# A change to a kernel

A Trainium2 kernel in raw Bass. Each change is traced through the code before it is run; then its result is given, and at the end why.

## The inputs

The reference program's inputs, by name, type and shape:

~~~text
x: float32 [32, 32, 512]
itok_B_0_23: int32 [32]
itok_B_0_2: int32 [32]
L0_cond_W: float32 [512, 512]
L0_cond_b: float32 [512]
L0_cond_lora_As: float32 [32, 512, 16]
L0_cond_lora_Bs: float32 [32, 16, 512]
L0_attn_Wq: float32 [512, 512]
L0_attn_Wk: float32 [512, 128]
L0_attn_Wv: float32 [512, 128]
L0_attn_Wo: float32 [512, 512]
L0_attn_cos: float32 [512, 16]
L0_attn_sin: float32 [512, 16]
L0_cond2_W: float32 [512, 512]
L0_cond2_lora_A: float32 [5, 512, 32]
L0_cond2_lora_B_w: float32 [512, 32]
L0_ffn_router_w: float32 [4, 512]
L0_ffn_A: float32 [4, 16, 512]
L0_ffn_B: float32 [4, 512, 16]
~~~

## The kernel

This version passes the check below. Parts that the changes do not touch are left out, as marked.

~~~python
from contextlib import ExitStack
import numpy as np
import concourse.bass as bass
from concourse import mybir
F32 = mybir.dt.float32
F32R = mybir.dt.float32r
I32 = mybir.dt.int32
ALU = mybir.AluOpType
ACT = mybir.ActivationFunctionType
AX = mybir.AxisListType
P = 128
B, T, D = 32, 32, 512
KT = D // P
G = 4
SEQ = B // G
TOK = SEQ * T
TT = TOK // P
HD, NG, PH = 16, 8, 4
R1, R2 = 16, 32
SLOTS, LABELS = 32, 5
E, R = 4, 16
EW = E * R + E
PAIRS = SEQ // 2
NEG = -3.0e38
STEPS = 9
POOL_SLOTS, ACT_SLOTS = 3, 2
C_ID, C_SEL, C_CAUSAL, C_KG, C_SLOT, C_LABEL, C_TRI, C_SIGN, C_N = 0, 128, 384, 416, 420, 428, 432, 464, 465
M_CS, M_BIAS, M_SMALL = 0, 2 * T, 2 * T + KT
M_N = M_SMALL + C_N - C_CAUSAL
W_RAT, W_BW, W_A2T, W_BT, W_N = 0, KT * EW, KT * EW + KT * P, KT * EW + KT * P + 2 * D, KT * EW + KT * P + 3 * D
def rope_rows():
    p = np.arange(P)
    return HD * (NG // 2 * (p // 64) + p % 32 // 8) + 8 * (p // 32 % 2) + p % 8
# ... lines 34 to 49 left out
def program(nc, xt, xn, idt, wt, wq, wkv, wo, w2, mix_in, small_in, lA, lB, consts, out):
    ctx = ExitStack()
    with ctx:
        def sb(name, shape, dt=F32):
            return ctx.enter_context(nc.sbuf_tensor(name, shape, dt))
        def sem(name):
            return ctx.enter_context(nc.semaphore(name))
        K = sb("K", [P, C_CAUSAL])
# ... lines 58 to 61 left out
        WT = [sb(f"WT{i}", [P, KT, D], F32R) for i in "hl"]
        Wqn = sb("Wqn", [P, KT, D])
        Wq = [sb(f"Wq{i}", [P, KT, PH, P], F32R) for i in "hl"]
        Wkv = [sb(f"Wkv{i}", [P, KT, 2, P], F32R) for i in "hl"]
        Won = Wqn
        Wo = [sb(f"Wo{i}", [P, PH, D], F32R) for i in "hl"]
        BT = [sb("BTh", [P, D], F32R),
              sb("BTl", [P, D], F32R)]
        RL = sb("RL", [P, LABELS, KT, EW])
        RS = sb("RS", [P, SEQ, KT, EW])
# ... lines 72 to 93 left out
        PT = sb("PT", [P, 2, 4, P])
        RTT = PT[0:EW].rearrange("p i s n -> p (i s n)")[:, 0:D]
# ... lines 96 to 99 left out
        RAT = early[:, W_RAT:W_BW].rearrange("p (c n) -> p c n", c=KT)
# ... lines 101 to 103 left out
        x1T = sb("x1T", [P, TT, KT, P])
        Wkvn = x1T[:].rearrange("p t (k n) m -> p (t k) n m", n=2)
        still = sb("still", [P, P])
        mid = sb("mid", [P, TT, EW])
# ... lines 108 to 117 left out
        bank = [ctx.enter_context(nc.psum_tensor(f"bank{i}", [P, 512], F32)) for i in range(8)]
        FR, SMALL, SC, YB, ZB, XB = bank[0:2], bank[2], bank[3:5], bank[5], bank[6], bank[7]
        d_ids, d_K, d_mix, d_kv, d_o, d_w2, d_small, d_bt, d_xres, d_rs, d_slot_pool, d_slot_act = map(
            sem, "d_ids d_K d_mix d_kv d_o d_w2 d_small d_bt d_xres d_rs d_slot_pool d_slot_act".split())
        d_W = [sem(f"d_W{k}") for k in range(KT)]
        d_q = [sem(f"d_q{k}") for k in range(2)]
# ... lines 124 to 126 left out
        RTT_ps, RTT_sb, C4_ps, C4_sb, RL_ps, RL_sb, BT_h, zeroed, signed, blank = map(
            sem, "RTT_ps RTT_sb C4_ps C4_sb RL_ps RL_sb BT_h zeroed signed blank".split())
        WT_h, WT_l, Wq_h, Wq_l, Wkv_h, Wkv_l, Wo_h, Wo_l, BT_l, xT_h, xT_l, yT_h, yT_l, cT_l = map(
            sem, "WT_h WT_l Wq_h Wq_l Wkv_h Wkv_l Wo_h Wo_l BT_l xT_h xT_l yT_h yT_l cT_l".split())
        h_ps, h_sb, y_half, y_ps, q_ps, q_sb, kv_ps, kv_sb, kx_sb, k_sin, q_sin, k_cos, q_cos = map(
            sem, "h_ps h_sb y_half y_ps q_ps q_sb kv_ps kv_sb kx_sb k_sin q_sin k_cos q_cos".split())
# ... lines 133 to 140 left out
        COS, SIN = mix[:, M_CS:M_CS + T], mix[:, M_CS + T:M_CS + 2 * T]
        bias = mix[:, M_BIAS:M_BIAS + KT]
        def small(col, n):
            return mix[:, M_SMALL + col - C_CAUSAL:M_SMALL + col - C_CAUSAL + n]
        def flat(ap):
            return ap.rearrange("p a b -> p (a b)")
        def load_slots(eng, g, seqs, arrived):
            for s in seqs:
                slot = eng.value_load(ids[0:1, 0, g * SEQ + s:g * SEQ + s + 1], min_val=0, max_val=SLOTS - 1)
                eng.dma_start(A1[g % 2][:, s].rearrange("p r k -> p (r k)"),
                              lA[bass.ds(slot, 1)].rearrange("a p n -> p (a n)")).then_inc(arrived, 16)
                eng.dma_start(B1[g % 2][R1 * s:R1 * (s + 1), :],
                              lB[bass.ds(slot, 1)].rearrange("a r o -> (a r) o")).then_inc(arrived, 16)
        block = ctx.enter_context(nc.Block())
        @block.sync
        def _(sp):
            xf = xn.rearrange("(g t s) u d -> g t (s u) d", g=G, t=TT)
            of = out.rearrange("(g t s) u d -> g t (s u) d", g=G, t=TT)
            def load_x_half(g, h):
                sp.dma_start(xF[g % 2][:, 2 * h:2 * h + 2], xt[g, :, 2 * h:2 * h + 2]).then_inc(d_x[g % 2][h], 16)
            def load_x(g):
                if g >= 2:
                    sp.wait_ge(h_ps, g - 1)
                    sp.wait_ge(xT_l, 2 * (g - 1))
                for h in range(2):
                    load_x_half(g, h)
            def load_labels(g):
                if g:
                    sp.wait_ge(mid_ps, TT * g)
                else:
                    sp.wait_ge(RL_sb, KT)
                    sp.wait_ge(BT_l, 1)
                for s in range(SEQ):
                    label = sp.value_load(ids[0:1, 1, g * SEQ + s:g * SEQ + s + 1], min_val=0, max_val=LABELS - 1)
                    sp.dma_start(RS[:, s].rearrange("p k n -> p (k n)"),
                                 RL[:, bass.ds(label, 1)].rearrange("p a k n -> p (a k n)")).then_inc(d_rs, 16)
            def load_xres(g):
                if g:
                    sp.wait_ge(x1_sb, TT * g)
                for t in range(TT):
                    sp.dma_start(xres[:, t, :], xf[g, t]).then_inc(d_xres, 16)
            def next_slots(g):
                if g >= 2:
                    sp.wait_ge(h_ps, g - 1)
                    sp.wait_ge(y_ps, 2 * (g - 1))
                load_slots(sp, g, range(SEQ), d_slot[g % 2])
            def load_w(k):
                sp.dma_start(Wn[:, k], wt[k]).then_inc(d_W[k], 16)
            def load_ids():
                sp.dma_start(ids[:], idt).then_inc(d_ids, 16)
            def load_wq(i):
                sp.dma_start(Wqn[:, 2 * i:2 * i + 2], wq[:, 2 * i:2 * i + 2]).then_inc(d_q[i], 16)
            def load_constants():
                sp.dma_start(K[:], consts[:, 0:C_CAUSAL]).then_inc(d_K, 16)
            def load_mix():
                sp.dma_start(mix[:], mix_in).then_inc(d_mix, 16)
            def first_slots():
                sp.wait_ge(d_ids, 16)
                load_slots(sp, 0, range(POOL_SLOTS + ACT_SLOTS, SEQ), d_slot[0])
            def load_wkv():
                sp.dma_start(Wkvn, wkv).then_inc(d_kv, 16)
            def load_w2():
                sp.wait_ge(WT_l, KT)
                sp.dma_start(W2[:], w2).then_inc(d_w2, 16)
            def load_small():
                sp.dma_start(early[:, 0:W_BT], small_in[:, 0:W_BT]).then_inc(d_small, 16)
            def load_wo():
                sp.wait_ge(Wq_l, KT)
                sp.dma_start(Won[:], wo).then_inc(d_o, 16)
            def load_b():
                sp.dma_start(Btn, small_in[:, W_BT:W_N]).then_inc(d_bt, 16)
            def store_tile(g, t):
                sp.wait_ge(fin_sb, TT * g + t + 1)
                sp.dma_start(of[g, t], x1[:, g % 2, t, :]).then_inc(d_out[g % 2], 16)
            load_ids()
            load_x_half(0, 0)
            load_x_half(0, 1)
            load_w(3)
            load_mix()
            first_slots()
            load_wkv()
            load_x(1)
            load_small()
            load_w2()
            load_wo()
            load_x(2)
            load_b()
            load_constants()
            next_slots(1)
            load_x(3)
            next_slots(2)
            next_slots(3)
            load_xres(0)
            load_labels(0)
            load_labels(1)
            load_xres(1)
            store_tile(0, 0)
            load_xres(2)
            store_tile(0, 1)
            load_labels(2)
            store_tile(1, 0)
            load_xres(3)
            store_tile(1, 1)
            load_labels(3)
            store_tile(2, 0)
            store_tile(2, 1)
            store_tile(3, 0)
            store_tile(3, 1)
            for i in range(2):
                sp.wait_ge(d_out[i], 16 * TT * G // 2)
        @block.scalar
        def _(act):
            def load_w(k):
                act.dma_start(Wn[:, k], wt[k]).then_inc(d_W[k], 16)
            def load_wq(i):
                act.dma_start(Wqn[:, 2 * i:2 * i + 2], wq[:, 2 * i:2 * i + 2]).then_inc(d_q[i], 16)
            def first_slot(i):
                act.wait_ge(d_ids, 16)
                load_slots(act, 0, [POOL_SLOTS + i], d_slot_act)
            def copy(dst, src):
                return nc.scalar.copy(dst, src)
            def load_exp():
                act.wait_ge(zeroed, 1)
                nc.scalar.activation(gs[:], gr[:], ACT.Exp)
            def x_high(g, h):
                act.wait_ge(d_x[g % 2][h], 16 * (g // 2 + 1))
                if g:
                    act.wait_ge(y_ps, 2 * g)
                copy(flat(xT[0][:, 2 * h:2 * h + 2]), flat(xF[g % 2][:, 2 * h:2 * h + 2])).then_inc(xT_h, 1)
            def w_high(k):
                act.wait_ge(d_W[k], 16)
                copy(WT[0][:, k], Wn[:, k]).then_inc(WT_h, 1)
            def wq_high(c):
                act.wait_ge(d_q[c // 2], 16)
                copy(flat(Wq[0][:, c]), Wqn[:, c]).then_inc(Wq_h, 1)
            def wo_high(h):
                act.wait_ge(d_o, 16)
                copy(Wo[0][:, h], Won[:, h]).then_inc(Wo_h, 1)
            def y_high(g, h):
                if g == 0:
                    act.wait_ge(d_mix, 16)
                act.wait_ge(y_ps, 2 * g + h + 1)
                for c in (2 * h, 2 * h + 1):
                    nc.scalar.activation(yS[0][:, c, :], FR[h][:, (c % 2) * TOK:(c % 2 + 1) * TOK], ACT.Identity,
                                         bias=bias[:, c:c + 1]).then_inc(yT_h, 1)
            def swap(dst, src):
                for r in range(0, P, 32):
                    i = copy(dst[r:r + 32], src[r ^ 32:(r ^ 32) + 32])
                return i
            def q_swap(g, h):
                act.wait_ge(q_ps, 2 * g + h + 1)
                swap(flat(qx[:, 2 * h:2 * h + 2]), FR[h][:]).then_inc(q_sb, 1)
            def kv_copy(g):
                act.wait_ge(kv_ps, g + 1)
                copy(flat(kv[:]), SMALL[:]).then_inc(kv_sb, 1)
            def k_swap(g):
                swap(kx[:], SMALL[:, 0:TOK]).then_inc(kx_sb, 1)
            def v_copy(g):
                act.wait_ge(vs_ps, g + 1)
                copy(Vbd[:].rearrange("p s h n -> p (s h n)"), SMALL[:]).then_inc(vbd_sb, 1)
            def rtt_copy():
                act.wait_ge(RTT_ps, 1)
                copy(RTT, YB[0:EW]).then_inc(RTT_sb, 1)
            def b_high():
                act.wait_ge(d_bt, 16)
                nc.scalar.mul(BT[0][:], Btn, 4.0).then_inc(BT_h, 1)
            def rl_copy(k, src):
                act.wait_ge(RL_ps, k + 1)
                copy(RL[:, :, k], src[:, 0:LABELS * EW].rearrange("p (l n) -> p l n", l=LABELS)).then_inc(RL_sb, 1)
            def exp(g, j):
                act.wait_ge(shifted, PAIRS * g + j + 1)
                nc.scalar.activation(flat(ex[:, j]), flat(sm[:, j % 2]), ACT.Exp, scale=HD ** -0.5).then_inc(exped, 1)
            def pt_copy(g, j, src):
                act.wait_ge(pt_ps, PAIRS * g + j + 1)
                copy(flat(PT[:, j % 2]), src[:]).then_inc(pt_sb, 1)
            def ctx_high(g, r, src):
                act.wait_ge(ctx_ps, 2 * g + r + 1)
                copy(cT[0][:, :, 4 * r:4 * r + 4, :].rearrange("p h s t -> p s h t"),
                     src[:].rearrange("p (s h t) -> p s h t", s=4, h=PH)).then_inc(ctx_sb, 1)
            def x1_cols(g, t, src):
                act.wait_ge(x1T_ps, TT * g + t + 1)
                copy(flat(x1T[:, t]), src[:]).then_inc(x1T_sb, 1)
            def last_cols(half, src):
                act.wait_ge(x1T_ps, TT * G + half)
                copy(flat(x1T[:, 1, 2 * half:2 * half + 2]), src[:, 0:D // 2]).then_inc(x1T_sb, 1)
            def gate_exp(g, ts, n=0):
                act.wait_ge(g_step, STEPS * (g + n) + 4)
                nc.scalar.activation(flat(le[:, ts]), flat(lm[:, ts]), ACT.Exp).then_inc(g_exp, 1)
            def mgT_copy(g, ts, src):
                act.wait_ge(mgT_ps, TT * g + ts.stop)
                copy(mgT[:, ts], src[:, 2 * P:4 * P].rearrange("p (t n) -> p t n", t=TT)[:, ts]).then_inc(mgT_h, ts.stop - ts.start)
            load_w(0)
            load_w(1)
            load_w(2)
            load_exp()
            first_slot(0)
            x_high(0, 0)
            w_high(0)
            first_slot(1)
            w_high(1)
            x_high(0, 1)
            w_high(2)
            load_wq(0)
            w_high(3)
            load_wq(1)
            wq_high(0)
            wq_high(1)
            wq_high(2)
            wq_high(3)
            y_high(0, 0)
            y_high(0, 1)
            x_high(1, 0)
            rtt_copy()
            x_high(1, 1)
            q_swap(0, 0)
            q_swap(0, 1)
            kv_copy(0)
            b_high()
            k_swap(0)
            rl_copy(0, ZB)
            wo_high(0)
            wo_high(1)
            rl_copy(1, YB)
            v_copy(0)
            rl_copy(2, XB)
            exp(0, 0)
            wo_high(2)
            y_high(1, 0)
            y_high(1, 1)
            x_high(2, 0)
            x_high(2, 1)
            rl_copy(3, ZB)
            exp(0, 1)
            exp(0, 2)
            kv_copy(1)
            k_swap(1)
            wo_high(3)
            q_swap(1, 0)
            exp(0, 3)
            pt_copy(0, 0, ZB)
            pt_copy(0, 1, YB)
            q_swap(1, 1)
            pt_copy(0, 2, YB)
            ctx_high(0, 0, ZB)
            pt_copy(0, 3, XB)
            exp(1, 0)
            ctx_high(0, 1, ZB)
            v_copy(1)
            y_high(2, 0)
            exp(1, 1)
            y_high(2, 1)
            x_high(3, 0)
            x_high(3, 1)
            x1_cols(0, 0, XB)
            x1_cols(0, 1, YB)
            pt_copy(1, 0, ZB)
            exp(1, 2)
            pt_copy(1, 1, YB)
            gate_exp(0, slice(0, TT))
            q_swap(2, 0)
            kv_copy(2)
            mgT_copy(0, slice(0, TT), XB)
            k_swap(2)
            ctx_high(1, 0, ZB)
            exp(1, 3)
            q_swap(2, 1)
            pt_copy(1, 2, YB)
            pt_copy(1, 3, XB)
            ctx_high(1, 1, ZB)
            exp(2, 0)
            v_copy(2)
            exp(2, 1)
# ... lines 413 to 428 left out
            pt_copy(2, 3, XB)
            ctx_high(2, 1, ZB)
            exp(3, 0)
            v_copy(3)
            exp(3, 1)
            pt_copy(3, 0, FR[0])
            x1_cols(2, 0, XB)
            x1_cols(2, 1, YB)
            exp(3, 2)
            pt_copy(3, 1, FR[1])
            exp(3, 3)
            ctx_high(3, 0, ZB)
            pt_copy(3, 2, FR[0])
            gate_exp(2, slice(0, TT))
            pt_copy(3, 3, FR[1])
            ctx_high(3, 1, SMALL)
            x1_cols(3, 0, SC[0])
            mgT_copy(2, slice(0, TT), XB)
            gate_exp(3, slice(0, 1))
            last_cols(0, FR[0])
            last_cols(1, FR[1])
            gate_exp(3, slice(1, 2), 1)
            mgT_copy(3, slice(0, 1), SC[0])
            mgT_copy(3, slice(1, 2), SC[1])
        @block.gpsimd
        def _(pool):
            def norm(g, j):
                pool.wait_ge(recip, PAIRS * g + j + 1)
                nc.gpsimd.tensor_tensor(ex[:, j], ex[:, j],
                                        ri[:, j, :, None].broadcast_to((P, 2 * NG, T)), ALU.mult).then_inc(normed, 1)
            def shift(g, j):
                pool.wait_ge(maxed, PAIRS * g + j + 1)
                nc.gpsimd.tensor_tensor(sm[:, j % 2], sm[:, j % 2], mx[:, j, :, None].broadcast_to((P, 2 * NG, T)),
                                        ALU.subtract).then_inc(shifted, 1)
            def k_times_cos(g):
                if g == 0:
                    pool.wait_ge(d_mix, 16)
                pool.wait_ge(kv_sb, g + 1)
                nc.gpsimd.tensor_tensor(qkc[:, PH].rearrange("p (s t) -> p s t", t=T), kv[:, 0].rearrange("p (s t) -> p s t", t=T),
                                        COS[:, None, :].broadcast_to((P, SEQ, T)), ALU.mult).then_inc(k_cos, 1)
            def k_times_sin(g):
                if g == 0:
                    pool.wait_ge(signed, 1)
                pool.wait_ge(kx_sb, g + 1)
                nc.gpsimd.tensor_tensor(qks[:, PH].rearrange("p (s t) -> p s t", t=T), kx[:].rearrange("p (s t) -> p s t", t=T),
                                        sin2[:, None, :].broadcast_to((P, SEQ, T)), ALU.mult).then_inc(k_sin, 1)
            def k_sum(g):
                pool.wait_ge(k_sin, g + 1)
                pool.wait_ge(k_cos, g + 1)
                nc.gpsimd.tensor_tensor(kr[:], qkc[:, PH], qks[:, PH], ALU.add).then_inc(k_rope, 1)
            def q_sum(g, h):
                pool.wait_ge(q_sin, 2 * g + h + 1)
                pool.wait_ge(q_cos, 2 * g + h + 1)
                s = slice(2 * h, 2 * h + 2)
                nc.gpsimd.tensor_tensor(qr[:, :, s, :].rearrange("p s h t -> p h s t"),
                                        qkc[:, s].rearrange("p h (s t) -> p h s t", t=T),
                                        qks[:, s].rearrange("p h (s t) -> p h s t", t=T), ALU.add).then_inc(q_rope, 1)
            def k_blocks(g, r):
                pool.wait_ge(k_rope, g + 1)
                nc.gpsimd.tensor_tensor(Kbd[:, 4 * r:4 * r + 4],
                                        kr[:, 4 * T * r:4 * T * (r + 1)].rearrange("p (s t) -> p s t", t=T)[:, :, None].broadcast_to((P, 4, NG // 2, T)),
                                        small(C_KG, NG // 2)[:, None, :, None].broadcast_to((P, 4, NG // 2, T)), ALU.mult).then_inc(kbd_sb, 1)
            def wkv_high():
                pool.wait_ge(d_kv, 16)
                nc.gpsimd.tensor_copy(Wkv[0][:], Wkvn).then_inc(Wkv_h, 1)
            def wkv_low():
                pool.wait_ge(Wkv_h, 1)
                nc.gpsimd.tensor_tensor(Wkv[1][:], Wkvn, Wkv[0][:].bitcast(F32), ALU.subtract).then_inc(Wkv_l, 1)
            def wo_low(h):
                pool.wait_ge(Wo_h, h + 1)
                nc.gpsimd.tensor_tensor(Wo[1][:, h], Won[:, h], Wo[0][:, h].bitcast(F32), ALU.subtract).then_inc(Wo_l, 1)
            def first_slots():
                pool.wait_ge(d_ids, 16)
                load_slots(pool, 0, range(POOL_SLOTS), d_slot_pool)
            first_slots()
            wkv_high()
            wkv_low()
            q_sum(0, 0)
            k_times_sin(0)
            k_times_cos(0)
            k_sum(0)
            k_blocks(0, 0)
            q_sum(0, 1)
            wo_low(0)
            shift(0, 0)
            wo_low(1)
            wo_low(2)
            k_blocks(0, 1)
            shift(0, 1)
            shift(0, 2)
            norm(0, 0)
            norm(0, 1)
            k_times_cos(1)
            k_times_sin(1)
            norm(0, 2)
            shift(0, 3)
            k_sum(1)
            wo_low(3)
            k_blocks(1, 0)
            q_sum(1, 0)
            norm(0, 3)
            q_sum(1, 1)
            shift(1, 0)
            norm(1, 0)
            k_blocks(1, 1)
            shift(1, 1)
            shift(1, 2)
            norm(1, 1)
            shift(1, 3)
            norm(1, 2)
            q_sum(2, 0)
            norm(1, 3)
            k_times_cos(2)
            k_times_sin(2)
            k_sum(2)
            q_sum(2, 1)
            k_blocks(2, 0)
            shift(2, 0)
            k_blocks(2, 1)
            shift(2, 1)
            norm(2, 0)
            norm(2, 1)
            shift(2, 2)
            shift(2, 3)
            norm(2, 2)
            q_sum(3, 0)
            norm(2, 3)
            k_times_cos(3)
            q_sum(3, 1)
            k_times_sin(3)
            k_sum(3)
            k_blocks(3, 0)
            k_blocks(3, 1)
            shift(3, 0)
            shift(3, 1)
            norm(3, 0)
            norm(3, 1)
            shift(3, 2)
            shift(3, 3)
            norm(3, 2)
            norm(3, 3)
        @block.vector
        def _(dve):
            V = nc.vector
            def x_low(g, h):
                dve.wait_ge(xT_h, 2 * g + h + 1)
                V.tensor_tensor(flat(xT[1][:, 2 * h:2 * h + 2]), flat(xF[g % 2][:, 2 * h:2 * h + 2]),
                                flat(xT[0][:, 2 * h:2 * h + 2].bitcast(F32)), ALU.subtract).then_inc(xT_l, 1)
            def w_low(k):
                dve.wait_ge(WT_h, k + 1)
                V.tensor_tensor(WT[1][:, k], Wn[:, k], WT[0][:, k].bitcast(F32), ALU.subtract).then_inc(WT_l, 1)
            def y_low(g, h):
                dve.wait_ge(yT_h, KT * g + 2 * h + 2)
                for c in (2 * h, 2 * h + 1):
                    V.scalar_tensor_tensor(out=yS[1][:, c], in0=FR[h][:, (c % 2) * TOK:(c % 2 + 1) * TOK], scalar=bias[:, c:c + 1],
                                           in1=yS[0][:, c].bitcast(F32), op0=ALU.add, op1=ALU.subtract).then_inc(yT_l, 1)
            def wq_low(c):
                dve.wait_ge(Wq_h, c + 1)
                V.tensor_tensor(flat(Wq[1][:, c]), Wqn[:, c], flat(Wq[0][:, c].bitcast(F32)), ALU.subtract).then_inc(Wq_l, 1)
            def sine_sign():
                dve.wait_ge(d_mix, 16)
                V.tensor_tensor(sin2[:], SIN, small(C_SIGN, 1).broadcast_to((P, T)), ALU.mult).then_inc(signed, 1)
            def c4_blocks():
                dve.wait_ge(C4_ps, 1)
                V.tensor_tensor(C4, XB[:, None, 0:EW].broadcast_to((P, 4, EW)),
                                small(C_LABEL, 4)[:, :, None].broadcast_to((P, 4, EW)), ALU.mult).then_inc(C4_sb, 1)
            def b_low():
                dve.wait_ge(BT_h, 1)
                V.scalar_tensor_tensor(out=BT[1][:], in0=Btn, scalar=4.0, in1=BT[0][:].bitcast(F32),
                                       op0=ALU.mult, op1=ALU.subtract).then_inc(BT_l, 1)
            def ctx_low(g, r, src):
                dve.wait_ge(ctx_sb, 2 * g + r + 1)
                V.tensor_tensor(cT[1][:, :, 4 * r:4 * r + 4, :].rearrange("p h s t -> p s h t"),
                                src[:].rearrange("p (s h t) -> p s h t", s=4, h=PH),
                                cT[0][:, :, 4 * r:4 * r + 4, :].bitcast(F32).rearrange("p h s t -> p s h t"),
                                ALU.subtract).then_inc(cT_l, 1)
            def adapter_mask(g):
                if g == 0:
                    dve.wait_ge(d_mix, 16)
                dve.wait_ge(h_ps, g + 1)
                V.tensor_tensor(hT[:].rearrange("p (q e t) -> p q e t", e=2, t=T),
                                SMALL[:, 0:2 * T].rearrange("p (e t) -> p e t", e=2)[:, None].broadcast_to((P, SEQ // 2, 2, T)),
                                small(C_SLOT, SEQ).rearrange("p (q e) -> p q e", e=2)[:, :, :, None].broadcast_to((P, SEQ // 2, 2, T)),
                                ALU.mult).then_inc(h_sb, 1)
            def mask(g, j):
                dve.wait_ge(sc_ps, PAIRS * g + j + 1)
                if g or j >= 2:
                    dve.wait_ge(exped, PAIRS * g + j - 1)
                V.tensor_tensor(sm[:, j % 2], SC[j % 2][:].rearrange("p (a s) -> p a s", s=T),
                                small(C_CAUSAL, T)[:, None].broadcast_to((P, 2 * NG, T)), ALU.add).then_inc(masked, 1)
            def top(g, j):
                dve.wait_ge(masked, PAIRS * g + j + 1)
                V.tensor_reduce(mx[:, j], sm[:, j % 2], AX.X, ALU.max).then_inc(maxed, 1)
            def sums(g, j):
                dve.wait_ge(exped, PAIRS * g + j + 1)
                V.tensor_reduce(su[:, j], ex[:, j], AX.X, ALU.add).then_inc(summed, 1)
                dve.wait_ge(summed, PAIRS * g + j + 1)
                V.reciprocal(ri[:, j], su[:, j]).then_inc(recip, 1)
            def q_cosine(g, h):
                s = slice(2 * h, 2 * h + 2)
                dve.wait_ge(q_sb, 2 * g + h + 1)
                if g:
                    dve.wait_ge(q_rope, 2 * g)
                V.tensor_tensor(qkc[:, s].rearrange("p h (s t) -> p (h s) t", t=T), FR[h][:].rearrange("p (a t) -> p a t", t=T),
                                COS[:, None, :].broadcast_to((P, 2 * SEQ, T)), ALU.mult).then_inc(q_cos, 1)
            def q_sine(g, h):
                s = slice(2 * h, 2 * h + 2)
                dve.wait_ge(q_sb, 2 * g + h + 1)
                if g:
                    dve.wait_ge(q_rope, 2 * g)
                else:
                    dve.wait_ge(signed, 1)
                V.tensor_tensor(qks[:, s].rearrange("p h (s t) -> p (h s) t", t=T), qx[:, s].rearrange("p h (s t) -> p (h s) t", t=T),
                                sin2[:, None, :].broadcast_to((P, 2 * SEQ, T)), ALU.mult).then_inc(q_sin, 1)
            def residual(g, t, src):
                dve.wait_ge(wo_ps, TT * g + t + 1)
                dve.wait_ge(d_xres, 16 * (TT * g + TT))
                if g >= 2:
                    dve.wait_ge(d_out[g % 2], 16 * TT * (g // 2))
                V.tensor_tensor(x1[:, g % 2, t], src[:], xres[:, t], ALU.add).then_inc(x1_sb, 1)
            def last_residual(half, src):
                dve.wait_ge(wo_ps, TT * G + half)
                cols = slice(D // 2 * half, D // 2 * (half + 1))
                V.tensor_tensor(x1[:, 1, 1, cols], src[:, 0:D // 2], xres[:, 1, cols], ALU.add).then_inc(x1_sb, 1)
            def gate_step(ins):
                ins.then_inc(g_step, 1)
            def gate_rank(g, ts, src, n=0):
                nt = ts.stop - ts.start
                dve.wait_ge(mid_ps, TT * g + ts.stop)
                V.tensor_copy(mid[:, ts], src[:, 0:2 * P].rearrange("p (t n) -> p t n", t=TT)[:, ts, 0:EW]).then_inc(mid_sb, 1)
                dve.wait_ge(mid_sb, g + n + 1)
                lg = mid[:, ts, E * R:EW]
                of_j, of_e = lg[:, :, None, :].broadcast_to((P, nt, E, E)), lg[:, :, :, None].broadcast_to((P, nt, E, E))
                gate_step(V.tensor_reduce(m1[:, ts], lg, AX.X, ALU.max))
                gate_step(V.tensor_tensor(above[:, ts, :, 0], of_j, of_e, ALU.is_ge))
                gate_step(V.tensor_tensor(above[:, ts, :, 1], of_j, of_e, ALU.is_gt))
                dve.wait_ge(g_step, STEPS * (g + n) + 1)
                gate_step(V.tensor_tensor(lm[:, ts], lg, m1[:, ts, None].broadcast_to((P, nt, E)), ALU.subtract))
                dve.wait_ge(g_step, STEPS * (g + n) + 3)
                gate_step(V.tensor_tensor(above[:, ts], above[:, ts], small(C_TRI, 2 * E * E)[:, None].rearrange(
                    "p a (e c j) -> p a e c j", e=E, c=2).broadcast_to((P, nt, E, 2, E)), ALU.mult))
                dve.wait_ge(g_step, STEPS * (g + n) + 5)
                gate_step(V.tensor_reduce(rk[:, ts], above[:, ts].rearrange("p t e c j -> p t e (c j)"), AX.X, ALU.add))
            def gate_weigh(g, ts, n=0):
                dve.wait_ge(g_step, STEPS * (g + n) + 6)
                dve.wait_ge(g_exp, g + n + 1)
                gate_step(V.scalar_tensor_tensor(out=gw[:, ts], in0=rk[:, ts], scalar=1.5, in1=le[:, ts],
                                                 op0=ALU.is_lt, op1=ALU.mult))
                dve.wait_ge(g_step, STEPS * (g + n) + 7)
                gate_step(V.tensor_reduce(gs[:, ts], gw[:, ts], AX.X, ALU.add))
                dve.wait_ge(g_step, STEPS * (g + n) + 8)
                gate_step(V.reciprocal(gr[:, ts], gs[:, ts]))
            def gate_rows(g, t, n=0):
                dve.wait_ge(g_step, STEPS * (g + n) + 9)
                for i in range(2):
                    V.scalar_tensor_tensor(out=mg[:, t, i].rearrange("p (e r) -> p e r", e=E),
                                           in0=mid[:, t, 0:E * R].rearrange("p (e r) -> p e r", e=E), scalar=gr[:, t:t + 1],
                                           in1=gw[:, t, :, None].broadcast_to((P, E, R)), op0=ALU.mult,
                                           op1=ALU.mult).then_inc(g_mid, 1)
            def mgT_low(g, ts, src):
                dve.wait_ge(mgT_h, TT * g + ts.stop)
                V.tensor_tensor(mgT[E * R:P, ts], src[E * R:P, 2 * P:4 * P].rearrange("p (t n) -> p t n", t=TT)[:, ts],
                                mgT[E * R:P, ts].bitcast(F32), ALU.subtract).then_inc(mgT_l, ts.stop - ts.start)
            def finish(g, t, src):
                dve.wait_ge(dl_ps, TT * g + t + 1)
                V.tensor_tensor(x1[:, g % 2, t], src[:], x1[:, g % 2, t], ALU.add).then_inc(fin_sb, 1)
            V.memset(still[:], 0.0).then_inc(blank, 1)
            V.memset(gr[:], 0.0).then_inc(zeroed, 1)
            x_low(0, 0)
            w_low(0)
            w_low(1)
            x_low(0, 1)
            w_low(2)
            w_low(3)
            sine_sign()
            adapter_mask(0)
            wq_low(0)
            wq_low(1)
            wq_low(2)
            wq_low(3)
            y_low(0, 0)
            y_low(0, 1)
            c4_blocks()
            x_low(1, 0)
            q_cosine(0, 0)
            x_low(1, 1)
            q_sine(0, 0)
            q_sine(0, 1)
            q_cosine(0, 1)
            mask(0, 0)
            top(0, 0)
            b_low()
            adapter_mask(1)
            sums(0, 0)
            mask(0, 1)
            top(0, 1)
            y_low(1, 0)
            y_low(1, 1)
            mask(0, 2)
            top(0, 2)
            sums(0, 1)
            x_low(2, 0)
            sums(0, 2)
            mask(0, 3)
            x_low(2, 1)
            top(0, 3)
            q_cosine(1, 0)
            q_sine(1, 0)
            sums(0, 3)
            q_sine(1, 1)
            q_cosine(1, 1)
            ctx_low(0, 0, ZB)
            mask(1, 0)
            mask(1, 1)
            top(1, 0)
            ctx_low(0, 1, ZB)
            sums(1, 0)
            adapter_mask(2)
            top(1, 1)
            residual(0, 0, XB)
            y_low(2, 0)
            mask(1, 2)
            y_low(2, 1)
            mask(1, 3)
            top(1, 2)
            residual(0, 1, YB)
            x_low(3, 0)
            sums(1, 1)
            gate_rank(0, slice(0, TT), XB)
            gate_weigh(0, slice(0, TT))
            gate_rows(0, 0)
            gate_rows(0, 1)
            top(1, 3)
            sums(1, 2)
            q_cosine(2, 0)
            mgT_low(0, slice(0, TT), XB)
            q_sine(2, 0)
            x_low(3, 1)
            ctx_low(1, 0, ZB)
            sums(1, 3)
            finish(0, 0, XB)
            finish(0, 1, YB)
            q_cosine(2, 1)
            q_sine(2, 1)
            mask(2, 0)
            top(2, 0)
            ctx_low(1, 1, ZB)
            sums(2, 0)
            mask(2, 1)
            top(2, 1)
            residual(1, 0, XB)
            adapter_mask(3)
            mask(2, 2)
            mask(2, 3)
            sums(2, 1)
            top(2, 2)
            top(2, 3)
            residual(1, 1, YB)
            y_low(3, 0)
            y_low(3, 1)
            sums(2, 2)
            gate_rank(1, slice(0, TT), XB)
            gate_weigh(1, slice(0, TT))
            gate_rows(1, 0)
            sums(2, 3)
            gate_rows(1, 1)
            q_cosine(3, 0)
            q_sine(3, 0)
            q_cosine(3, 1)
            q_sine(3, 1)
            mgT_low(1, slice(0, TT), XB)
            finish(1, 0, XB)
            finish(1, 1, YB)
            ctx_low(2, 0, ZB)
# ... lines 803 to 840 left out
        def _(pe):
            def mm(dst, lhsT, rhs, start, stop):
                return nc.tensor.matmul(dst, lhsT, rhs, start=start, stop=stop)
            def mm3(dst, lhsT, rhs, start, stop):
                mm(dst, lhsT[0], rhs[0], start, False)
                mm(dst, lhsT[0], rhs[1], False, False)
                return mm(dst, lhsT[1], rhs[0], False, stop)
            def keep_clock(n, dst):
                pe.wait_ge(blank, 1)
                for _ in range(n):
                    mm(dst[:, 0:P], still[:], still[:], True, True)
            def tr(dst, src, n=P):
                return nc.tensor.transpose(dst, src, ident[0:n, 0:n])
            def adapter_in(g):
                pe.wait_ge(d_slot[g % 2], 16 * 2 * (SEQ * (g // 2 + 1) - (0 if g % 2 else POOL_SLOTS + ACT_SLOTS)))
                if g == 0:
                    pe.wait_ge(d_slot_pool, 16 * 2 * POOL_SLOTS)
                    pe.wait_ge(d_slot_act, 16 * 2 * ACT_SLOTS)
                for h in range(2):
                    pe.wait_ge(d_x[g % 2][h], 16 * (g // 2 + 1))
                w = A1[g % 2][:].rearrange("p s r k -> p (s r) k")
                if g:
                    pe.wait_ge(vbd_sb, g)
                for k in range(KT):
                    for q in range(SEQ // 2):
                        i = mm(SMALL[2 * R1 * q:2 * R1 * (q + 1), 0:2 * T], w[:, 2 * R1 * q:2 * R1 * (q + 1), k],
                               xF[g % 2][:, k, 2 * T * q:2 * T * (q + 1)], k == 0, k == KT - 1)
                i.then_inc(h_ps, 1)
            def y_product(c, k, u, r, first=False):
                nc.tensor.matmul(FR[c // 2][:, (c % 2) * TOK:(c % 2 + 1) * TOK], WT[u][:, k, P * c:P * (c + 1)], xT[r][:, k],
                                 start=first, stop=False, skip_group_check=True)
            def y_first(k):
                pe.wait_ge(WT_h, k + 1)
                pe.wait_ge(xT_h, k // 2 + 1)
                for c in range(KT):
                    y_product(c, k, 0, 0, c % 2 == 0 and k == 0)
            def y_first_low(k):
                pe.wait_ge(xT_l, k // 2 + 1)
                for c in range(KT):
                    y_product(c, k, 0, 1)
                pe.wait_ge(WT_l, k + 1)
                for c in range(KT):
                    y_product(c, k, 1, 0)
            def y_base(g, c):
                pe.wait_ge(xT_l, 2 * (g + 1))
                pe.wait_ge(q_cos, 2 * (g - 1) + c // 2 + 1)
                for k in range(KT):
                    y_product(c, k, 0, 0, c % 2 == 0 and k == 0)
                    y_product(c, k, 0, 1)
                    y_product(c, k, 1, 0)
            def y_adapter(g, h):
                if h:
                    pe.wait_ge(y_half, g + 1)
                else:
                    pe.wait_ge(h_sb, g + 1)
                for n in range(2):
                    for e in ((1, 0) if h else (0, 1)):
                        rows, b = slice(P // 2 * e, P // 2 * (e + 1)), e ^ h
                        i = nc.tensor.matmul(FR[b][:, n * TOK + P * e:n * TOK + P * (e + 1)],
                                             B1[g % 2][rows, P * (2 * b + n):P * (2 * b + n + 1)], hT[rows, P * e:P * (e + 1)],
                                             start=False, stop=True, skip_group_check=True)
                        if h and n:
                            i.then_inc(y_ps, 1)
                if h == 0:
                    i.then_inc(y_half, 1)
            def q_tile(g, q):
                if g == 0:
                    pe.wait_ge(Wq_l, KT)
                pe.wait_ge(yT_l, KT * (g + 1))
                dst = FR[q // 2][:, (q % 2) * TOK:(q % 2 + 1) * TOK]
                for c in range(KT):
                    i = mm3(dst, [w[:, c, q] for w in Wq], [z[:, c] for z in yS], c == 0, c == KT - 1)
                if q % 2:
                    i.then_inc(q_ps, 1)
            def kv_tile(g, n):
                if g == 0:
                    pe.wait_ge(Wkv_l, 1)
                pe.wait_ge(yT_l, KT * (g + 1))
                for c in range(KT):
                    i = mm3(SMALL[:, TOK * n:TOK * (n + 1)], [w[:, c, n] for w in Wkv], [z[:, c] for z in yS], c == 0, c == KT - 1)
                if n:
                    i.then_inc(kv_ps, 1)
            def v_spread(g):
                if g == 0:
                    pe.wait_ge(d_K, 16)
                pe.wait_ge(kx_sb, g + 1)
                for s in range(SEQ):
                    for a in range(4):
                        i = mm(SMALL[T * a:T * (a + 1), 64 * s:64 * (s + 1)], kv[:, 1, T * s:T * (s + 1)],
                               K[:, C_SEL + 64 * a:C_SEL + 64 * (a + 1)], True, True)
                i.then_inc(vs_ps, 1)
            def fold_router():
                pe.wait_ge(d_small, 16)
                pe.wait_ge(d_w2, 16)
                for c in range(KT):
                    i = mm(YB[0:EW], RAT[:, c], W2[:, c], c == 0, c == KT - 1)
                i.then_inc(RTT_ps, 1)
            def fold_label_b():
                for c in range(KT):
                    i = mm(XB[:, 0:EW], Bw4[:, c], RAT[:, c], c == 0, c == KT - 1)
                i.then_inc(C4_ps, 1)
            def fold_labels(k, dst):
                pe.wait_ge(RTT_sb, 1)
                pe.wait_ge(C4_sb, 1)
                pe.wait_ge(d_K, 16)
                if k == 3:
                    pe.wait_ge(RL_sb, 1)
                mm(dst[:, 0:LABELS * EW], RTT[:, P * k:P * (k + 1)], ident[0:EW, None, 0:EW].broadcast_to((EW, LABELS, EW)), True, False)
                mm(dst[:, 0:4 * EW], A2T[:, 0, k], C4.rearrange("p l n -> p (l n)"), False, False)
                mm(dst[:, 4 * EW:LABELS * EW], A2T[:, 1, k], C4[:, 3], False, True).then_inc(RL_ps, 1)
            def scores(g, r):
                pe.wait_ge(q_rope, 2 * g + 2)
                if g or r:
                    pe.wait_ge(masked, PAIRS * g + 2 * r)
                pe.wait_ge(kbd_sb, 2 * g + r + 1)
                for s in range(4):
                    for i in range(2):
                        rows = slice(P // 2 * i, P // 2 * (i + 1))
                        m = mm(SC[i][:, P * s:P * (s + 1)], qr[rows, 4 * r + s].rearrange("p h t -> p (h t)"),
                               Kbd[rows, 4 * r + s].rearrange("p g t -> p (g t)"), True, True)
                        if s == 3:
                            m.then_inc(sc_ps, 1)
            def p_transposes(g, j, dst):
                if g == 0 and j < 2:
                    pe.wait_ge(RL_sb, KT)
                if 0 < g < G - 1 and j >= 2:
                    pe.wait_ge(fin_sb, TT * g)
                pe.wait_ge(normed, PAIRS * g + j + 1)
                for s in range(4):
                    i = tr(dst[:, P * s:P * (s + 1)], flat(ex[:, j])[:, P * s:P * (s + 1)])
                i.then_inc(pt_ps, 1)
            def context(g, r, dst):
                pe.wait_ge(pt_sb, PAIRS * g + 2 * (r + 1))
                pe.wait_ge(vbd_sb, g + 1)
                if r:
                    pe.wait_ge(cT_l, 2 * g + 1)
                for s in range(4):
                    for q in range(NG // 2):
                        half, rows = q // 2, slice(2 * T * (q % 2), 2 * T * (q % 2 + 1))
                        i = mm(dst[2 * HD * q:2 * HD * (q + 1), P * s:P * (s + 1)], Vbd[rows, 4 * r + s, half],
                               PT[rows, half, s], True, True)
                i.then_inc(ctx_ps, 1)
            def project(g, t, half, dst):
                pe.wait_ge(cT_l, 2 * g + t + 1)
                if g == 0:
                    pe.wait_ge(Wo_l, PH)
                for h in (2 * half, 2 * half + 1):
                    i = mm3(dst[:], [c[:, h, 4 * t:4 * t + 4].rearrange("p s t -> p (s t)") for c in cT],
                            [w[:, h] for w in Wo], h == 0, h == PH - 1)
                if half:
                    i.then_inc(wo_ps, 1)
            def project_cols(half, dst):
                pe.wait_ge(cT_l, 2 * G)
                cols = slice(D // 2 * half, D // 2 * (half + 1))
                for h in range(PH):
                    i = mm3(dst[:, 0:D // 2], [c[:, h, SEQ // 2:SEQ].rearrange("p s t -> p (s t)") for c in cT],
                            [w[:, h, cols] for w in Wo], h == 0, h == PH - 1)
                i.then_inc(wo_ps, 1)
            def last_transposes(half, dst):
                pe.wait_ge(x1_sb, TT * G + half)
                for k in range(2):
                    i = tr(dst[:, P * k:P * (k + 1)], x1[:, 1, 1, P * (2 * half + k):P * (2 * half + k + 1)])
                i.then_inc(x1T_ps, 1)
            def x1_transposes(g, t, dst):
                pe.wait_ge(x1_sb, TT * g + t + 1)
                for k in range(KT):
                    i = tr(dst[:, P * k:P * (k + 1)], x1[:, g % 2, t, P * k:P * (k + 1)])
                i.then_inc(x1T_ps, 1)
            def mid_logits(g, t, dst):
                pe.wait_ge(x1T_sb, TT * g + t + 1 + (g == G - 1 and t))
                pe.wait_ge(d_rs, 16 * SEQ * (g + 1))
                for k in range(KT):
                    for s in range(4):
                        i = mm(dst[T * s:T * (s + 1), P * t:P * t + EW], x1T[:, t, k, T * s:T * (s + 1)], RS[:, 4 * t + s, k],
                               k == 0, k == KT - 1)
                i.then_inc(mid_ps, 1)
            def mid_transpose(g, t, dst):
                pe.wait_ge(g_mid, 2 * (TT * g + t + 1))
                tr(dst[:, P * (TT + t):P * (TT + t + 1)], flat(mg[:, t])).then_inc(mgT_ps, 1)
            def delta(g, t, dst, copied=TT):
                pe.wait_ge(mgT_l, TT * g + copied)
                if g == 0:
                    pe.wait_ge(BT_l, 1)
                mm(dst[:], mgT[:, t], BT[0][:], True, False)
                mm(dst[:], mgT[:, t], BT[1][:], False, True).then_inc(dl_ps, 1)
# ... lines 1026 to 1175 left out
def kernel(**inputs):
# ... lines 1177 to 1179 left out
    def tiles(w):
        return w.reshape(KT, P, -1).transpose(1, 0, 2)
# ... lines 1182 to 1184 left out
    bw4 = np.tile(tiles(bw), (1, 1, 4)).reshape(P, -1)
    a2t = np.concatenate([a2[i:i + 4].transpose(0, 2, 1).reshape(4 * R2, D) for i in range(2)], 1)
    bt = np.tile(fB.transpose(0, 2, 1).reshape(E * R, D), (2, 1))
# ... lines 1188 to 1206 left out
    for name, v in laid:
        arrays[name] = np.ascontiguousarray(v)
        args.append(nc.dram_tensor(name, arrays[name].shape, mybir.dt.from_np(arrays[name].dtype), kind="ExternalInput").ap())
    args.append(nc.dram_tensor("out", (B, T, D), F32, kind="ExternalOutput").ap())
# ... lines 1211 to 1214 left out
~~~

## The check

Each version is built for the chip and then run in the instruction-level simulator with its race detector on. The run must end, and the outputs must be finite and agree with the reference within bounds. A version can fail by a data race, a semaphore race, a deadlock, NaN or inf, wrong values, a read of memory that it has not written, or a refusal by the build. The simulator fills memory that was never written with NaN and refuses most reads of bytes that still belong to an earlier tile.

## Change 1, to the kernel above

~~~diff
--- before.py
+++ after.py
@@ -273,6 +273,9 @@
             def wq_high(c):
                 act.wait_ge(d_q[c // 2], 16)
                 copy(flat(Wq[0][:, c]), Wqn[:, c]).then_inc(Wq_h, 1)
+            def wkv_high(i):
+                act.wait_ge(d_kv, 16)
+                copy(Wkv[0][:, 2 * i:2 * i + 2], Wkvn[:, 2 * i:2 * i + 2]).then_inc(Wkv_h, 1)
             def wo_high(h):
                 act.wait_ge(d_o, 16)
                 copy(Wo[0][:, h], Won[:, h]).then_inc(Wo_h, 1)
@@ -347,6 +350,8 @@
             wq_high(1)
             wq_high(2)
             wq_high(3)
+            wkv_high(0)
+            wkv_high(1)
             y_high(0, 0)
             y_high(0, 1)
             x_high(1, 0)
@@ -488,31 +493,17 @@
                 nc.gpsimd.tensor_tensor(Kbd[:, 4 * r:4 * r + 4],
                                         kr[:, 4 * T * r:4 * T * (r + 1)].rearrange("p (s t) -> p s t", t=T)[:, :, None].broadcast_to((P, 4, NG // 2, T)),
                                         small(C_KG, NG // 2)[:, None, :, None].broadcast_to((P, 4, NG // 2, T)), ALU.mult).then_inc(kbd_sb, 1)
-            def wkv_high():
-                pool.wait_ge(d_kv, 16)
-                nc.gpsimd.tensor_copy(Wkv[0][:], Wkvn).then_inc(Wkv_h, 1)
-            def wkv_low():
-                pool.wait_ge(Wkv_h, 1)
-                nc.gpsimd.tensor_tensor(Wkv[1][:], Wkvn, Wkv[0][:].bitcast(F32), ALU.subtract).then_inc(Wkv_l, 1)
-            def wo_low(h):
-                pool.wait_ge(Wo_h, h + 1)
-                nc.gpsimd.tensor_tensor(Wo[1][:, h], Won[:, h], Wo[0][:, h].bitcast(F32), ALU.subtract).then_inc(Wo_l, 1)
             def first_slots():
                 pool.wait_ge(d_ids, 16)
                 load_slots(pool, 0, range(POOL_SLOTS), d_slot_pool)
             first_slots()
-            wkv_high()
-            wkv_low()
             q_sum(0, 0)
             k_times_sin(0)
             k_times_cos(0)
             k_sum(0)
             k_blocks(0, 0)
             q_sum(0, 1)
-            wo_low(0)
             shift(0, 0)
-            wo_low(1)
-            wo_low(2)
             k_blocks(0, 1)
             shift(0, 1)
             shift(0, 2)
@@ -523,7 +514,6 @@
             norm(0, 2)
             shift(0, 3)
             k_sum(1)
-            wo_low(3)
             k_blocks(1, 0)
             q_sum(1, 0)
             norm(0, 3)
@@ -585,6 +575,13 @@
             def wq_low(c):
                 dve.wait_ge(Wq_h, c + 1)
                 V.tensor_tensor(flat(Wq[1][:, c]), Wqn[:, c], flat(Wq[0][:, c].bitcast(F32)), ALU.subtract).then_inc(Wq_l, 1)
+            def wkv_low(i):
+                dve.wait_ge(Wkv_h, i + 1)
+                V.tensor_tensor(Wkv[1][:, 2 * i:2 * i + 2], Wkvn[:, 2 * i:2 * i + 2], Wkv[0][:, 2 * i:2 * i + 2].bitcast(F32),
+                                ALU.subtract).then_inc(Wkv_l, 1)
+            def wo_low(h):
+                dve.wait_ge(Wo_h, h + 1)
+                V.tensor_tensor(Wo[1][:, h], Won[:, h], Wo[0][:, h].bitcast(F32), ALU.subtract).then_inc(Wo_l, 1)
             def sine_sign():
                 dve.wait_ge(d_mix, 16)
                 V.tensor_tensor(sin2[:], SIN, small(C_SIGN, 1).broadcast_to((P, T)), ALU.mult).then_inc(signed, 1)
@@ -706,6 +703,8 @@
             wq_low(1)
             wq_low(2)
             wq_low(3)
+            wkv_low(0)
+            wkv_low(1)
             y_low(0, 0)
             y_low(0, 1)
             c4_blocks()
@@ -737,6 +736,10 @@
             sums(0, 3)
             q_sine(1, 1)
             q_cosine(1, 1)
+            wo_low(0)
+            wo_low(1)
+            wo_low(2)
+            wo_low(3)
             ctx_low(0, 0, ZB)
             mask(1, 0)
             mask(1, 1)
@@ -914,7 +917,7 @@
                     i.then_inc(q_ps, 1)
             def kv_tile(g, n):
                 if g == 0:
-                    pe.wait_ge(Wkv_l, 1)
+                    pe.wait_ge(Wkv_l, 2)
                 pe.wait_ge(yT_l, KT * (g + 1))
                 for c in range(KT):
                     i = mm3(SMALL[:, TOK * n:TOK * (n + 1)], [w[:, c, n] for w in Wkv], [z[:, c] for z in yS], c == 0, c == KT - 1)
~~~

### Trace

1. Hunks in order.
   - Act gains `wkv_high(i)`: waits `d_kv` at 16, reads `Wkvn[:, 2i:2i+2]`, writes `Wkv[0][:, 2i:2i+2]`, increments `Wkv_h`.
   - Its two calls stand between `wq_high(3)` and `y_high(0, 0)`.
   - Pool loses `wkv_high`, `wkv_low` and four `wo_low` calls.
   - DVE gains `wkv_low(i)` (waits `Wkv_h` at i+1, writes `Wkv[1]`, increments `Wkv_l`) and `wo_low(h)` (waits `Wo_h` at h+1, writes `Wo[1][:, h]`, increments `Wo_l`).
   - DVE calls `wkv_low` twice after `wq_low(3)`, and `wo_low` four times between `q_cosine(1, 1)` and `ctx_low(0, 0, ZB)`.
   - PE `kv_tile` now waits `Wkv_l` at 2.

2. Shapes. TOK = 256, TT = 2, KT = 4, so `x1T` is [128, 2, 4, 128]. `"p t (k n) m -> p (t k) n m"` with n=2 gives k=2 and `Wkvn` = [128, 4, 2, 128]. Steps are t 512, k 256, n 128; t and k merge at step 256. `Wkv[0]` is [128, 4, 2, 128]. The slices 0:2 and 2:4 are [128, 2, 2, 128] on both sides and together cover all four chunks. `Wo[1][:, h]`, `Won[:, h]` and `Wo[0][:, h]` are each [128, 512]. The operands agree in shape.

3. Are the new operands legal on Act and DVE? Everything moved is in SBUF and starts at partition 0, so the Trainium skill's VectorE warning about two SBUF inputs starting in different quadrants is not met. The F32R outputs match `wq_high` and `wq_low` in form: a copy into the high part, then a subtract with the high part bitcast to F32. No buffer is added, so space is unchanged. These operands raise nothing.

4. Can Act stall on `act.wait_ge(d_kv, 16)`? SP issues ids, two x halves, `load_w(3)`, `load_mix`, `first_slots` (waits only `d_ids`), then `load_wkv`, which has no wait. The first SP wait on compute is in `load_w2`, on `WT_l` at 4, after `load_wkv` and `load_small`. The kv load therefore needs nothing from Act. It is one DMA of 16 on its own semaphore, so 16 means the data has landed. No cycle starts here.

5. Counts for kv. Act's completions take `Wkv_h` to 1 and then 2. DVE `wkv_low(0)` waits 1 and reads chunks 0:2; `wkv_low(1)` waits 2 and reads 2:4. `Wkv_l` reaches 2 after both. PE waits 2, then reads all c = 0..3 of both parts for n = 0 and 1. Each semaphore has one incrementing engine, and the skill gives ScalarE and VectorE queues as strict FIFO. PE's reads of `Wkv[0]` are covered too: each `wkv_low` completion follows the high copy it waited for. Both the data order and the semaphore order hold.

6. Does DVE block at `wkv_low` on something behind it? Act needs `wq_high(3)` first, which waits `d_q[1]`, issued by Act's own earlier `load_wq(1)`. Before that Act waits on x, w and q loads, `zeroed` (an early DVE memset) and `d_ids`. None needs DVE past `wkv_low`. `y_low(0, 0)` then waits `yT_h` at 2, from `y_high(0, 0)`, which waits `y_ps`. PE's y path needs `xT_l`, `WT_l` and `h_sb`; `x_low(0, *)`, `w_low(0..3)` and `adapter_mask(0)` all precede `wkv_low`. The chain advances.

7. Is `Wkvn` overwritten while still read? It is `x1T`. Its first later writer is Act `x1_cols(0, 0, XB)`, which waits `x1T_ps` at 1. PE increments that after `x1_transposes(0, 0)`, which waits `x1_sb` at 1 from DVE `residual(0, 0, XB)`. That follows `wkv_low(1)` on DVE's FIFO queue, and PE has separately waited `Wkv_l` at 2 in `kv_tile(0, ...)`, whose result the scores consume. The write therefore comes after both reads.

8. The `wo` move. `load_wo` overwrites `Wqn` after `Wq_l` at 4, and each `wq_low(c)` completion follows its `wq_high(c)`. Act runs `wo_high(0)`, (1), later (2), and (3) after `k_swap(1)` and before `q_swap(1, 0)`. DVE first passes `q_cosine(1, 0)`, which waits `q_sb` at 3, and `q_cosine(1, 1)`, at 4, from `q_swap(1, 1)`. Both swaps stand after `wo_high(3)` in Act's queue, so `Wo_h` is already 4 when `wo_low(0..3)` run. They cannot block.

9. Who needs `Wo_l`? PE `project(0, ...)` waits `cT_l` at t+1 and `Wo_l` at 4. `cT_l` 1 comes from `ctx_low(0, 0, ZB)`, directly behind `wo_low(3)`. Could anything before the four `wo_low` need a projection? `q_cosine(1, 1)` needs `q_swap(1, 1)`, behind `pt_copy(0, 0)` and `pt_copy(0, 1)`. Those need `normed` 1 and 2 and `RL_sb` 4, and thus `sums(0, 0)` and `sums(0, 1)`, both earlier on DVE. PE's call order is left out, but previously `cT_l` 1 also came only after `q_cosine(1, 1)`, so a `project` already had to stand behind that point. The delay adds no edge back to PE.

10. Waits removed from Pool: `d_kv` 16, `Wkv_h` 1, `Wo_h` 1, 2, 3 and 4. Did a later Pool write lean on them?
    - `q_sum(0, 0)` waits `q_sin` and `q_cos`; `k_times_sin(0)` and `k_times_cos(0)` wait `kx_sb` and `kv_sb`, which pass through PE's new `Wkv_l` wait.
    - `shift(0, 0)` has `maxed` 1 for the data it changes, and `shift(0, 1)` has `maxed` 2.
    - `k_blocks(0, 1)` formerly followed `Wo_h` 3, now only `k_rope` 1. It makes the first write to `Kbd[:, 4:8]`, and `scores(0, 1)` waits `kbd_sb` 2. No earlier reader of that half exists under that name.
    - `k_blocks(1, 0)` formerly followed `Wo_h` 4. Pool still waits `kx_sb` 2 in `k_times_sin(1)`, and `k_swap(1)` directly precedes `wo_high(3)` on Act, so the ordering against scores over `Kbd` loses nothing.

11. Might `Kbd` share bytes with the early weights? Its declaration is left out. `load_labels(0)` waits `RL_sb` and `BT_l` before writing `RS`, which fits the early data sitting in `RS`. Also `Wo_h` 3 never ordered the copy-out of `fold_labels(3)`, `rl_copy(3, ZB)`, which stands after `wo_high(2)`. The printed lines give no lost guard there.

12. PSUM. The moved work touches no bank, and later bank accesses by Act and DVE still follow their semaphores: `y_high` waits `y_ps`, `y_low` waits `yT_h`, `ctx_low` waits `ctx_sb`. ZB is held longer, since `ctx_low(0, 0, ZB)` runs later. PE's next `context(0, 1, ZB)` waits `cT_l` at 1, so it follows that read. Act's `ctx_high(0, 1, ZB)` waits `ctx_ps` 2. The late read is guarded.

13. Weighing: no fault was found. The riskiest new access is DVE's read of `Wkvn` in bytes that later become `x1T`, closed by `x1_cols` waiting on `x1T_ps` through `x1_sb` and DVE's queue order. What remains is the unseen aliases and PE's call order. The forecast is a pass.

Verdict before the run: it passes the check (chance of passing: 92 in 100).

### Result

The version passed the check.

## Why change 1 passed

A near version deadlocked:

~~~text
DeadlockException: Deadlock detected!
simulate(): machine quiescent with 60 timeline(s) still parked — deadlock:
  core 0 I-1147: parked on SemWait { wait: SyncWait { sync_type: semaphore, id: 153, ant_name: Some("y_ps"), wait_mode: sem_ge_imm, wait_value: Some(3), wait_reg: None }, receive_overhead_ns: 8 }
  core 0 I-1420: parked on SemWait { wait: SyncWait { sync_type: semaphore, id: 170, ant_name: Some("maxed"), wait_mode: sem_ge_imm, wait_value: Some(2), wait_reg: None }, receive_overhead_ns: 35 }
[cut]
~~~

From that version to this one:

~~~diff
--- before.py
+++ after.py
@@ -717,8 +717,4 @@
             mask(0, 0)
             top(0, 0)
-            wo_low(0)
-            wo_low(1)
-            wo_low(2)
-            wo_low(3)
             b_low()
             adapter_mask(1)
@@ -741,4 +737,8 @@
             q_sine(1, 1)
             q_cosine(1, 1)
+            wo_low(0)
+            wo_low(1)
+            wo_low(2)
+            wo_low(3)
             ctx_low(0, 0, ZB)
             mask(1, 0)
~~~

The riskiest point is where DVE waits for Act's high parts of `wo`. `wo_low(3)` waits `Wo_h` at 4, and Act issues `wo_high(3)` only after `y_high(1, 0)`, `y_high(1, 1)`, `exp(0, 1)` and `exp(0, 2)`.

In the near version the four `wo_low` calls stood before `b_low()` and `adapter_mask(1)`. DVE then held at `wo_low(3)`. `adapter_mask(1)` never raised `h_sb` to 2, so `y_adapter(1, 0)` could not run and `y_ps` could not reach 3. Act's `y_high(1, 0)` waits for exactly that 3, as the message prints, and `wo_high(3)` is behind it. The other printed wait, `maxed` at 2, is likely Pool's `shift(0, 1)`, because `top(0, 1)` is also behind `wo_low(3)` on DVE. The DVE wait itself is in the cut part.

Here the calls follow `q_cosine(1, 1)`, whose `dve.wait_ge(q_sb, 2 * g + h + 1)` is 4. That count comes from `q_swap(1, 1)`, which Act issues after `wo_high(3)`. By then `adapter_mask(1)` and `top(0, 1)` have long been issued, and `Wo_h` is 4.

The deciding rule comes from the code's waits plus the strict FIFO queues of ScalarE and VectorE that the Trainium skill states: a wait must not stand ahead of work that its own increment needs.

The trace in hindsight. The forecast was right. Step 8 decided it: both `q_swap` calls of group 1 stand after `wo_high(3)`, so `Wo_h` is 4 before any `wo_low`.

Step 10 is false in "now only k_rope 1": `k_blocks(0, 1)` also follows `shift(0, 0)`, which holds Pool for `maxed` 1. For `k_blocks(1, 0)` step 10 leans on `kx_sb` 2; `shift(0, 3)`, earlier on Pool, also protects `Kbd[:, 0:4]`: its `maxed` 4 needs `sc_ps` 4, hence all scores of group 0.

Steps 9, 11 and 12 leaned on the left-out call order of PE and buffer declarations. The simulator pass settles these doubts for the check; a chip run is not run.

To carry over. When a waiting step moves to another engine's in-order queue, list what the producer's queue must pass before it signals, and check that none of it needs an instruction placed behind the new wait.
